# PSUM re-layout into whole banks with paired slices, bank-granular waits in the ReLU layers, and a reordered logit section of the DeepFM kernel

A Trainium2 kernel in raw Bass, reviewed for correctness before it was run.

## The reference

~~~python
import numpy as np
import jax
import jax.numpy as jnp
def _softmax(x, axis=-1):
    return jax.nn.softmax(x, axis=axis)
def _gelu(x):
    return jax.nn.gelu(x, approximate=True)
def _silu(x):
    return jax.nn.silu(x)
def _sigmoid(x):
    return jax.nn.sigmoid(x)
def _layernorm(x, axis=-1, eps=1e-05):
    m = jnp.mean(x, axis=axis, keepdims=True)
    v = jnp.var(x, axis=axis, keepdims=True)
    return (x - m) / jnp.sqrt(v + eps)
def _scatter_add(tgt, idx, src, axis=0):
    return tgt.at[idx].add(src)
def _segment_sum(src, seg, n):
    return jax.ops.segment_sum(src, seg, n)
kernel_name = 'mk_rec_standalone_d1_rec_r8_6785fb'
def setup_inputs(seed: int=0):
    np.random.seed(seed)
    _w = jnp.asarray
    def _rec_inputs():
        import jax
        import jax.numpy as jnp
        _rk = jax.random.key(seed)
        r_x_dense = -0.000692196 + 0.998807 * jax.random.normal(jax.random.fold_in(_rk, 1), (512, 13), jnp.float32)
        r_x_sparse = jnp.stack([jax.random.randint(jax.random.fold_in(jax.random.fold_in(_rk, 2), 0), (512,), 0, 99999, jnp.int32), jax.random.randint(jax.random.fold_in(jax.random.fold_in(_rk, 2), 1), (512,), 0, 12499, jnp.int32), jax.random.randint(jax.random.fold_in(jax.random.fold_in(_rk, 2), 2), (512,), 4, 99997, jnp.int32), jax.random.randint(jax.random.fold_in(jax.random.fold_in(_rk, 2), 3), (512,), 2, 99997, jnp.int32), jax.random.randint(jax.random.fold_in(jax.random.fold_in(_rk, 2), 4), (512,), 1, 99988, jnp.int32), jax.random.randint(jax.random.fold_in(jax.random.fold_in(_rk, 2), 5), (512,), 1, 99996, jnp.int32), jax.random.randint(jax.random.fold_in(jax.random.fold_in(_rk, 2), 6), (512,), 12, 99997, jnp.int32), jax.random.randint(jax.random.fold_in(jax.random.fold_in(_rk, 2), 7), (512,), 17, 99995, jnp.int32), jax.random.randint(jax.random.fold_in(jax.random.fold_in(_rk, 2), 8), (512,), 0, 99998, jnp.int32), jax.random.randint(jax.random.fold_in(jax.random.fold_in(_rk, 2), 9), (512,), 0, 99998, jnp.int32), jax.random.randint(jax.random.fold_in(jax.random.fold_in(_rk, 2), 10), (512,), 3, 99993, jnp.int32), jax.random.randint(jax.random.fold_in(jax.random.fold_in(_rk, 2), 11), (512,), 0, 99993, jnp.int32), jax.random.randint(jax.random.fold_in(jax.random.fold_in(_rk, 2), 12), (512,), 1, 99988, jnp.int32), jax.random.randint(jax.random.fold_in(jax.random.fold_in(_rk, 2), 13), (512,), 0, 99997, jnp.int32), jax.random.randint(jax.random.fold_in(jax.random.fold_in(_rk, 2), 14), (512,), 3, 99993, jnp.int32), jax.random.randint(jax.random.fold_in(jax.random.fold_in(_rk, 2), 15), (512,), 10, 99994, jnp.int32), jax.random.randint(jax.random.fold_in(jax.random.fold_in(_rk, 2), 16), (512,), 10, 99998, jnp.int32), jax.random.randint(jax.random.fold_in(jax.random.fold_in(_rk, 2), 17), (512,), 18, 99979, jnp.int32), jax.random.randint(jax.random.fold_in(jax.random.fold_in(_rk, 2), 18), (512,), 1, 99996, jnp.int32), jax.random.randint(jax.random.fold_in(jax.random.fold_in(_rk, 2), 19), (512,), 6, 99987, jnp.int32), jax.random.randint(jax.random.fold_in(jax.random.fold_in(_rk, 2), 20), (512,), 6, 12500, jnp.int32), jax.random.randint(jax.random.fold_in(jax.random.fold_in(_rk, 2), 21), (512,), 2, 12500, jnp.int32), jax.random.randint(jax.random.fold_in(jax.random.fold_in(_rk, 2), 22), (512,), 7, 12498, jnp.int32), jax.random.randint(jax.random.fold_in(jax.random.fold_in(_rk, 2), 23), (512,), 2, 99999, jnp.int32), jax.random.randint(jax.random.fold_in(jax.random.fold_in(_rk, 2), 24), (512,), 29, 99990, jnp.int32), jax.random.randint(jax.random.fold_in(jax.random.fold_in(_rk, 2), 25), (512,), 10, 99986, jnp.int32)], axis=1)
        return (r_x_dense, r_x_sparse)
    r_x_dense, r_x_sparse = _rec_inputs()
    def _L0_rec_setup():
        import jax, jax.numpy as jnp
        import numpy as np
        F = 26
        V = 12500
        D = 32
        DENSE = 13
        HID = (1024, 512, 256)
        B = 2048
        key = jax.random.key(seed)
        ks = jax.random.split(key, 16)
        x_sparse = jax.random.randint(ks[0], (B, F), 0, V, dtype=jnp.int32)
        x_dense = jax.random.normal(ks[1], (B, DENSE), dtype=jnp.float32)
        emb_tables = jax.random.normal(ks[2], (F, V, D), dtype=jnp.float32) * 0.05
        lin_tables = jax.random.normal(ks[3], (F, V), dtype=jnp.float32) * 0.05
        dnn_in = F * D + DENSE
        dims = (dnn_in,) + HID
        params = {}
        for i in range(len(HID)):
            params[f'W{i}'] = jax.random.normal(ks[4 + i], (dims[i], dims[i + 1]), dtype=jnp.float32) * (1.0 / np.sqrt(dims[i]))
            params[f'b{i}'] = jnp.zeros((dims[i + 1],), dtype=jnp.float32)
        Wout = jax.random.normal(ks[10], (HID[-1], 1), dtype=jnp.float32) * (1.0 / np.sqrt(HID[-1]))
        bout = jnp.zeros((1,), dtype=jnp.float32)
        return dict(x_sparse=x_sparse, x_dense=x_dense, emb_tables=emb_tables, lin_tables=lin_tables, W0=params['W0'], b0=params['b0'], W1=params['W1'], b1=params['b1'], W2=params['W2'], b2=params['b2'], Wout=Wout, bout=bout)
    _L0_rec_all = _L0_rec_setup()
    _L0_rec_in = {k: v for k, v in _L0_rec_all.items() if k in ('emb_tables', 'lin_tables', 'W0', 'b0', 'W1', 'b1', 'W2', 'b2', 'Wout', 'bout')}
    del _L0_rec_all
    return {'r_x_dense': r_x_dense, 'r_x_sparse': r_x_sparse, 'L0_rec_emb_tables': _L0_rec_in['emb_tables'], 'L0_rec_lin_tables': _L0_rec_in['lin_tables'], 'L0_rec_W0': _L0_rec_in['W0'], 'L0_rec_b0': _L0_rec_in['b0'], 'L0_rec_W1': _L0_rec_in['W1'], 'L0_rec_b1': _L0_rec_in['b1'], 'L0_rec_W2': _L0_rec_in['W2'], 'L0_rec_b2': _L0_rec_in['b2'], 'L0_rec_Wout': _L0_rec_in['Wout'], 'L0_rec_bout': _L0_rec_in['bout']}
def reference(r_x_dense, r_x_sparse, L0_rec_emb_tables, L0_rec_lin_tables, L0_rec_W0, L0_rec_b0, L0_rec_W1, L0_rec_b1, L0_rec_W2, L0_rec_b2, L0_rec_Wout, L0_rec_bout):
    import jax
    import jax.numpy as jnp
    def _L0_rec_ref(x_sparse, x_dense, emb_tables, lin_tables, W0, b0, W1, b1, W2, b2, Wout, bout):
        import jax, jax.numpy as jnp
        import numpy as np
        F = 26
        V = 12500
        D = 32
        DENSE = 13
        HID = (1024, 512, 256)
        B = 2048
        f_idx = jnp.arange(F)[None, :]
        emb = emb_tables[f_idx, x_sparse]
        lin = lin_tables[f_idx, x_sparse]
        linear_logit = lin.sum(axis=1)
        s = emb.sum(axis=1)
        fm_logit = 0.5 * ((s * s).sum(axis=-1) - (emb * emb).sum(axis=(1, 2)))
        h = jnp.concatenate([emb.reshape(emb.shape[0], F * D), x_dense], axis=1)
        h = jax.nn.relu(h @ W0 + b0)
        h = jax.nn.relu(h @ W1 + b1)
        h = jax.nn.relu(h @ W2 + b2)
        dnn_logit = (h @ Wout + bout)[:, 0]
        return jax.nn.sigmoid(linear_logit + fm_logit + dnn_logit)
    y = _L0_rec_ref(r_x_sparse, r_x_dense, L0_rec_emb_tables, L0_rec_lin_tables, L0_rec_W0, L0_rec_b0, L0_rec_W1, L0_rec_b1, L0_rec_W2, L0_rec_b2, L0_rec_Wout, L0_rec_bout)
    return y
_drawn_inputs = setup_inputs
def setup_inputs(seed=0):
    import zlib
    import numpy as np
    out = dict(_drawn_inputs(seed))
    spreads = {'L0_rec_b0': (0.0, 0.766), 'L0_rec_b1': (0.0, 0.636), 'L0_rec_b2': (0.0, 0.272)}
    factors = {}
    for name, (base, spread) in spreads.items():
        noise = np.random.default_rng([zlib.crc32(name.encode()), seed]).standard_normal(out[name].shape)
        drawn = base * np.exp(spread * noise) if base else spread * noise
        out[name] = jnp.asarray(drawn.astype(out[name].dtype))
    for name, factor in factors.items():
        out[name] = (out[name] * factor).astype(out[name].dtype)
    return out
~~~

## The kernel before

This version failed with a data race:

~~~text
PsumBankConflict: PSUM bank conflict (core 0): Activation READ(ps1) and the earlier PE WRITE(ps1) both use PSUM bank 0, partitions 0-31, and nothing orders them: the earlier instruction is PE instruction #52 and engine Activation is only synchronized with PE instructions through #49. Two engines may not access one 2048-byte PSUM bank within the same 32-partition quadrant at the same time, reads included and whether or not their bytes overlap (here partitions 0-127 on PE and 0-127 on Activation): the bank is one single-ported RAM per partition and the hardware does not arbitrate. On trn2 the NEFF runs to completion and NRT reports TRAINIUM_NC_ERROR_TYPE_PSUM_COLLISION (NRT_EXEC_COMPLETED_WITH_ERR, code 1004), a colliding read can return corrupted data and a colliding Activation or DVE write is mostly dropped; measured for every pairing of a PE write, an Activation read or write and a DVE read or write in one block, clean across quadrants and across banks. Order the two with a semaphore wait, or put them on different banks. (neuron-cc's scheduler fences such pairs, in a pass concourse does not run; Tile serializes the accesses to each PSUM bank.)
Prior Instruction I-599 :  PE Matmult out=[dt.float32@ps1_set+384:[[1024, 128], [1, 128]]] in=[dt.float32@x_t_set+640:[[896, 128], [1, 128]], dt.float32@w0_sb_set+5504:[[7168, 128], [1, 128]]] start_tensor_calc=False stop_tensor_calc=True tile_size=(128, 128) tile_position=(0, 0)  update:S[l0_done]++1
[cut]
~~~

~~~python
from contextlib import ExitStack
import concourse.bass as bass
from concourse import mybir
ALU = mybir.AluOpType
ACT = mybir.ActivationFunctionType
AX = mybir.AxisListType
F32 = mybir.dt.float32
I32 = mybir.dt.int32
P = 128
BLOCK = 32
LOOPED_BLOCKS = 4
LAST_GROUPS = (2, 2)
def deepfm(nc, table, slots, w0, w1, w2, dense_t, columns, out):
    rows, ROW = table.shape
    D = ROW - 1
    BATCH = out.shape[0]
    DENSE = dense_t.shape[0]
    IN, H1 = w0.shape
    H2, H3 = w2.shape
    FEATURES = (IN - DENSE) // D
    VOCAB = rows // FEATURES
    PER_QUAD = P // BLOCK
    QUADS = FEATURES // PER_QUAD
    TAIL = IN - QUADS * P
    PAIR = TAIL - DENSE
    assert D == BLOCK and PAIR == P // 2
    BLOCKS = BATCH // BLOCK
    UNIT = 2 * QUADS + 1
    GATHERS = BLOCKS // 2 * UNIT
    GROUP_IDS = LOOPED_BLOCKS // 2 * UNIT
    M1, M2, M3 = H1 // P, H2 // P, H3 // P
    SLICES = QUADS + 1
    ORDER = [QUADS] + list(range(QUADS))
    LOOPS = (BLOCKS - sum(LAST_GROUPS)) // LOOPED_BLOCKS
    WIDTH = LOOPED_BLOCKS * BLOCK
    B0, B1, B2 = 0, M1, M1 + M2
    WOUT = B2 + M3
    BOUT = WOUT + M3
    SEL = BOUT + 1
    COLUMNS = columns.shape[1]
    def peeled():
        first, number = LOOPS * LOOPED_BLOCKS, LOOPS
        for blocks in LAST_GROUPS:
            yield first, blocks, number
            first, number = first + blocks, number + 1
    def arrived(slice_, first, blocks):
        return (first + blocks) * 8 if slice_ == QUADS else (first + blocks) * 16
    with ExitStack() as ctx:
        def sb(name, shape, dt=F32):
            return ctx.enter_context(nc.sbuf_tensor(name, shape, dt))
        def ps(name, shape):
            return ctx.enter_context(nc.psum_tensor(name, shape, F32))
        def sem(name):
            return ctx.enter_context(nc.semaphore(name))
        slot = sb("slot", [P, 2 * GATHERS], I32)
        wrap = sb("wrap", [P, GATHERS])
        wrapped = sb("wrapped", [P, GATHERS])
        clamped = sb("clamped", [P, GATHERS])
        row_id = sb("row_id", [P, GATHERS], I32)
        group_id = sb("group_id", [P, GROUP_IDS], I32)
        quad_rows = sb("quad_rows", [P, QUADS, LOOPED_BLOCKS, ROW])
        pair_rows = sb("pair_rows", [P, LOOPED_BLOCKS // 2, ROW])
        dense = sb("dense", [P, BATCH])
        x_t = sb("x_t", [P, SLICES, WIDTH])
        w0_sb = sb("w0_sb", [P, SLICES, H1])
        w1_sb = sb("w1_sb", [P, M1, H2])
        w2_sb = sb("w2_sb", [P, M2, H3])
        col = sb("col", [P, COLUMNS])
        weight = sb("weight", [P, 2])
        warm = sb("warm", [1, 1])
        h1 = sb("h1", [P, M1, WIDTH])
        h2 = sb("h2", [P, M2, WIDTH])
        h3 = sb("h3", [P, M3, WIDTH])
        lin = sb("lin", [P, QUADS, LOOPED_BLOCKS])
        pair_lin = sb("pair_lin", [P, LOOPED_BLOCKS // 2])
        lin_sum = sb("lin_sum", [P, LOOPED_BLOCKS])
        x_sq = sb("x_sq", [P, SLICES, WIDTH])
        emb_sum = sb("emb_sum", [P, WIDTH])
        sq_sum = sb("sq_sum", [P, WIDTH])
        s_sq = sb("s_sq", [P, WIDTH])
        probs = sb("probs", [1, BATCH])
        ps1 = ps("ps1", [P, M1, WIDTH])
        ps2 = ps("ps2", [P, M2, WIDTH])
        ps3 = ps("ps3", [P, M3, WIDTH])
        ps_s = ps("ps_s", [P, 512])
        ps_logit = ps("ps_logit", [1, 512])
        slot_loaded = sem("slot_loaded")
        col_loaded = sem("col_loaded")
        dense_loaded = sem("dense_loaded")
        w0_loaded = [sem(f"w0_loaded{k}") for k in range(SLICES)]
        w1_loaded = sem("w1_loaded")
        w2_loaded = sem("w2_loaded")
        warm_set = sem("warm_set")
        weight_set = sem("weight_set")
        id_step = sem("id_step")
        row_id_ready = sem("row_id_ready")
        ids_ready = [sem(f"ids_ready{k}") for k in range(SLICES)]
        may_gather = sem("may_gather")
        gathered = [sem(f"gathered{k}") for k in range(SLICES)]
        x_ready = sem("x_ready")
        l0_done = sem("l0_done")
        h1_ready = sem("h1_ready")
        l1_done = sem("l1_done")
        h2_ready = sem("h2_ready")
        l2_done = sem("l2_done")
        h3_ready = sem("h3_ready")
        taken = sem("taken")
        sum_step = sem("sum_step")
        squares_ready = sem("squares_ready")
        emb_sum_ready = sem("emb_sum_ready")
        lin_ready = sem("lin_ready")
        sq_sum_ready = sem("sq_sum_ready")
        sums_used = sem("sums_used")
        s_done = sem("s_done")
        s_sq_ready = sem("s_sq_ready")
        logit_done = sem("logit_done")
        probs_ready = sem("probs_ready")
        stored = sem("stored")
        block = ctx.enter_context(nc.Block())
        @block.sync
        def _(sp):
            sp.dma_start(slot[:], slots).then_inc(slot_loaded, 16)
            for k in ORDER[:2]:
                n = TAIL if k == QUADS else P
                sp.dma_start(w0_sb[0:n, k, :], w0[k * P:k * P + n, :]).then_inc(w0_loaded[k], 16)
            sp.dma_start(dense[PAIR:TAIL, :], dense_t).then_inc(dense_loaded, 16)
            sp.dma_start(col[:], columns).then_inc(col_loaded, 16)
            for k in ORDER[2:]:
                sp.dma_start(w0_sb[:, k, :], w0[k * P:k * P + P, :]).then_inc(w0_loaded[k], 16)
            sp.dma_start(w1_sb[:], w1.rearrange("(m p) n -> p m n", p=P)).then_inc(w1_loaded, 16)
            sp.dma_start(w2_sb[:], w2.rearrange("(m p) n -> p m n", p=P)).then_inc(w2_loaded, 16)
            sp.wait_ge(probs_ready, LOOPS + len(LAST_GROUPS))
            sp.dma_start(out.rearrange("(a b) -> a b", a=1), probs[:]).then_inc(stored, 16)
            sp.wait_ge(stored, 16)
        @block.gpsimd
        def _(pool):
            def gather(slice_, dst, index):
                pool.indirect_dma_start(
                    out=dst, out_offset=None, in_=table,
                    in_offset=bass.IndirectOffsetOnAxis(ap=index, axis=0),
                ).then_inc(gathered[slice_], 16)
            def gather_group(blocks, number):
                for k in ORDER:
                    pool.wait_ge(ids_ready[k], number + 1)
                    pool.sem_inc(may_gather, 1)
                    for b in range(blocks // 2 if k == QUADS else blocks):
                        if k == QUADS:
                            dst, at = pair_rows[:, b, :], b * UNIT + UNIT - 1
                        else:
                            dst, at = quad_rows[:, k, b, :], b // 2 * UNIT + b % 2 * QUADS + k
                        gather(k, dst, group_id[:, at:at + 1])
            with pool.Fori(0, LOOPS) as g:
                gather_group(LOOPED_BLOCKS, g)
            for first, blocks, number in peeled():
                gather_group(blocks, number)
        @block.vector
        def _(dve):
            nc.vector.memset(warm[:], 0.0).then_inc(warm_set, 1)
            nc.vector.memset(weight[:, 0:1], -0.5).then_inc(weight_set, 1)
            nc.vector.memset(weight[:, 1:2], 0.5 / PER_QUAD).then_inc(weight_set, 1)
            dve.wait_ge(slot_loaded, 16)
            raw = slot[:, 0:GATHERS]
            nc.vector.tensor_scalar(wrap[:], raw, 0.0, float(VOCAB), ALU.is_lt, ALU.mult).then_inc(id_step, 1)
            dve.wait_ge(id_step, 1)
            nc.vector.tensor_tensor(wrapped[:], wrap[:], raw, ALU.add).then_inc(id_step, 1)
            dve.wait_ge(id_step, 2)
            nc.vector.tensor_scalar(clamped[:], wrapped[:], 0.0, float(VOCAB - 1),
                                    ALU.max, ALU.min).then_inc(id_step, 1)
            dve.wait_ge(id_step, 3)
            nc.vector.tensor_tensor(row_id[:], clamped[:], slot[:, GATHERS:2 * GATHERS],
                                    ALU.add).then_inc(row_id_ready, 1)
            dve.wait_ge(row_id_ready, 1)
            def slice_ids(ids, k):
                ids = ids.rearrange("p (u c) -> p u c", c=UNIT)
                if k == QUADS:
                    return ids[:, :, UNIT - 1]
                return ids[:, :, 0:UNIT - 1].rearrange("p u (b q) -> p u b q", q=QUADS)[:, :, :, k]
            def place_ids(k, first, blocks):
                ids = blocks // 2 * UNIT
                nc.vector.tensor_copy(slice_ids(group_id[:, 0:ids], k),
                                      slice_ids(row_id[:, bass.ds(first // 2 * UNIT, ids)], k)
                                      ).then_inc(ids_ready[k], 1)
            for k in ORDER:
                place_ids(k, 0, LOOPED_BLOCKS)
            def turn_group(first, blocks, number, following):
                width = blocks * BLOCK
                dve.wait_ge(l0_done, number * M1)
                dve.wait_ge(squares_ready, number)
                for k in ORDER:
                    dve.wait_ge(gathered[k], arrived(k, first, blocks))
                    if k == QUADS:
                        both = x_t[0:PAIR, k, 0:width].rearrange("p (n h b) -> p n h b", h=2, b=BLOCK)
                        for h in range(2):
                            nc.vector.transpose(both[:, :, h, :], pair_rows[h * PAIR:(h + 1) * PAIR, 0:blocks // 2, 0:D])
                        nc.vector.tensor_copy(x_t[PAIR:TAIL, k, 0:width],
                                              dense[PAIR:TAIL, bass.ds(first * BLOCK, width)]).then_inc(x_ready, 1)
                        nc.vector.tensor_copy(pair_lin[:, 0:blocks // 2], pair_rows[:, 0:blocks // 2, D]
                                              ).then_inc(taken, 1)
                    else:
                        nc.vector.transpose(x_t[:, k, 0:width].rearrange("p (n b) -> p n b", b=BLOCK),
                                            quad_rows[:, k, 0:blocks, 0:D]).then_inc(x_ready, 1)
                        nc.vector.tensor_copy(lin[:, k, 0:blocks], quad_rows[:, k, 0:blocks, D]
                                              ).then_inc(taken, 1)
                    if following:
                        place_ids(k, *following)
            def sum_group(blocks, number):
                width = blocks * BLOCK
                dve.wait_ge(sums_used, number)
                dve.wait_ge(taken, (number + 1) * SLICES)
                nc.vector.tensor_reduce(emb_sum[:, 0:width], x_t[:, 0:QUADS, 0:width].rearrange("p q b -> p b q"),
                                        AX.X, ALU.add).then_inc(sum_step, 1)
                nc.vector.tensor_reduce(lin_sum[:, 0:blocks], lin[:, :, 0:blocks].rearrange("p q n -> p n q"),
                                        AX.X, ALU.add).then_inc(sum_step, 1)
                dve.wait_ge(sum_step, number * 3 + 1)
                nc.vector.tensor_tensor(emb_sum[0:PAIR, 0:width], emb_sum[0:PAIR, 0:width],
                                        x_t[0:PAIR, QUADS, 0:width], ALU.add).then_inc(emb_sum_ready, 1)
                dve.wait_ge(sum_step, number * 3 + 2)
                by_half = lin_sum[:, 0:blocks].rearrange("p (n h) -> p n h", h=2)
                for h in range(2):
                    rows_ = slice(h * PAIR, (h + 1) * PAIR)
                    nc.vector.tensor_tensor(by_half[rows_, :, h], by_half[rows_, :, h], pair_lin[rows_, 0:blocks // 2],
                                            ALU.add).then_inc(lin_ready, 1)
                dve.wait_ge(squares_ready, number + 1)
                nc.vector.tensor_reduce(sq_sum[:, 0:width], x_sq[:, 0:QUADS, 0:width].rearrange("p q b -> p b q"),
                                        AX.X, ALU.add).then_inc(sum_step, 1)
                dve.wait_ge(sum_step, number * 3 + 3)
                nc.vector.tensor_tensor(sq_sum[0:PAIR, 0:width], sq_sum[0:PAIR, 0:width],
                                        x_sq[0:PAIR, QUADS, 0:width], ALU.add).then_inc(sq_sum_ready, 1)
            dve.wait_ge(dense_loaded, 16)
            with dve.Fori(0, LOOPS) as g:
                turn_group(g * LOOPED_BLOCKS, LOOPED_BLOCKS, g, ((g + 1) * LOOPED_BLOCKS, LOOPED_BLOCKS))
                sum_group(LOOPED_BLOCKS, g)
            for first, blocks, number in peeled():
                rest = BLOCKS - first - blocks
                turn_group(first, blocks, number, (first + blocks, rest) if rest else None)
                sum_group(blocks, number)
        @block.tensor
        def _(pe):
            def layer(ps_, w, m, k, rhs, start, stop):
                return nc.tensor.matmul(ps_, w[0:rhs.shape[0], k, m * P:m * P + P], rhs,
                                        start=start, stop=stop, skip_group_check=True)
            def multiply_group(blocks, number, load_waits):
                width = blocks * BLOCK
                per_bank = 512 // WIDTH
                for i, k in enumerate(ORDER):
                    if load_waits:
                        pe.wait_ge(w0_loaded[k], 16)
                    pe.wait_ge(x_ready, number * SLICES + i + 1)
                    n = TAIL if k == QUADS else P
                    for m in range(M1):
                        mm = layer(ps1[:, m, 0:width], w0_sb, m, k, x_t[0:n, k, 0:width],
                                   start=(i == 0 and m % per_bank == 0), stop=(i == SLICES - 1))
                        if i == SLICES - 1:
                            mm.then_inc(l0_done, 1)
                if load_waits:
                    pe.wait_ge(w1_loaded, 16)
                early = M1 // 2
                for k in range(early):
                    pe.wait_ge(h1_ready, number * M1 + k + 1)
                    for m in range(M2):
                        layer(ps2[:, m, 0:width], w1_sb, m, k, h1[:, k, 0:width],
                              start=(k == 0 and m % per_bank == 0), stop=False)
                for m in range(M2):
                    for k in range(early, M1):
                        if m == 0:
                            pe.wait_ge(h1_ready, number * M1 + k + 1)
                        mm = layer(ps2[:, m, 0:width], w1_sb, m, k, h1[:, k, 0:width],
                                   start=False, stop=(k == M1 - 1))
                    mm.then_inc(l1_done, 1)
                pe.wait_ge(emb_sum_ready, number + 1)
                nc.tensor.matmul(ps_s[:, 0:width], col[:, SEL:SEL + P], emb_sum[:, 0:width],
                                 start=True, stop=True).then_inc(s_done, 1)
                pe.wait_ge(probs_ready, number)
                pe.wait_ge(lin_ready, (number + 1) * 2)
                for b in range(blocks):
                    nc.tensor.matmul(ps_logit[:, b * BLOCK:(b + 1) * BLOCK], lin_sum[:, b:b + 1],
                                     col[:, SEL:SEL + BLOCK], start=(b == 0), stop=False, skip_group_check=True)
                pe.wait_ge(sq_sum_ready, number + 1)
                nc.tensor.matmul(ps_logit[:, 0:width], weight[:, 0:1], sq_sum[:, 0:width],
                                 start=False, stop=False, skip_group_check=True).then_inc(sums_used, 1)
                if load_waits:
                    pe.wait_ge(w2_loaded, 16)
                for k in range(M2):
                    pe.wait_ge(h2_ready, number * M2 + k + 1)
                    for m in range(M3):
                        mm = layer(ps3[:, m, 0:width], w2_sb, m, k, h2[:, k, 0:width],
                                   start=(k == 0 and m % per_bank == 0), stop=(k == M2 - 1))
                        if k == M2 - 1:
                            mm.then_inc(l2_done, 1)
                pe.wait_ge(s_sq_ready, number + 1)
                nc.tensor.matmul(ps_logit[:, 0:width], weight[:, 1:2], s_sq[:, 0:width],
                                 start=False, stop=False, skip_group_check=True)
                for k in range(M3):
                    pe.wait_ge(h3_ready, number * M3 + k + 1)
                    mm = nc.tensor.matmul(ps_logit[:, 0:width], col[:, WOUT + k:WOUT + k + 1], h3[:, k, 0:width],
                                          start=False, stop=(k == M3 - 1), skip_group_check=True)
                mm.then_inc(logit_done, 1)
            pe.wait_ge(col_loaded, 16)
            pe.wait_ge(weight_set, 2)
            with pe.Fori(0, LOOPS) as g:
                multiply_group(LOOPED_BLOCKS, g, True)
            for _, blocks, number in peeled():
                multiply_group(blocks, number, False)
        @block.scalar
        def _(act):
            def relu_layer(h, ps_, slices, bias_at, width, number, done, ready):
                for m in range(slices):
                    act.wait_ge(done, number * slices + m + 1)
                    nc.scalar.activation(h[:, m, 0:width], ps_[:, m, 0:width], ACT.Relu,
                                         bias=col[:, bias_at + m:bias_at + m + 1]).then_inc(ready, 1)
            def activate_group(first, blocks, number):
                width = blocks * BLOCK
                relu_layer(h1, ps1, M1, B0, width, number, l0_done, h1_ready)
                act.wait_ge(sq_sum_ready, number)
                nc.scalar.activation(x_sq[:, 0:QUADS, 0:width], x_t[:, 0:QUADS, 0:width], ACT.Square)
                nc.scalar.activation(x_sq[0:PAIR, QUADS, 0:width], x_t[0:PAIR, QUADS, 0:width],
                                     ACT.Square).then_inc(squares_ready, 1)
                relu_layer(h2, ps2, M2, B1, width, number, l1_done, h2_ready)
                act.wait_ge(s_done, number + 1)
                nc.scalar.activation(s_sq[:, 0:width], ps_s[:, 0:width], ACT.Square).then_inc(s_sq_ready, 1)
                relu_layer(h3, ps3, M3, B2, width, number, l2_done, h3_ready)
                act.wait_ge(logit_done, number + 1)
                nc.scalar.activation(probs[:, bass.ds(first * BLOCK, width)], ps_logit[:, 0:width], ACT.Sigmoid,
                                     bias=col[0:1, BOUT:BOUT + 1]).then_inc(probs_ready, 1)
            act.wait_ge(warm_set, 1)
            nc.scalar.activation(warm[:], warm[:], ACT.Sigmoid)
            act.wait_ge(col_loaded, 16)
            with act.Fori(0, LOOPS) as g:
                activate_group(g * LOOPED_BLOCKS, LOOPED_BLOCKS, g)
            for first, blocks, number in peeled():
                activate_group(first, blocks, number)
def kernel(r_x_dense, r_x_sparse, L0_rec_emb_tables, L0_rec_lin_tables, L0_rec_W0, L0_rec_b0,
           L0_rec_W1, L0_rec_b1, L0_rec_W2, L0_rec_b2, L0_rec_Wout, L0_rec_bout):
    import numpy as np
    import concourse.bacc as bacc
    from concourse.bass_utils import run_bass_kernel_spmd
    emb, lin = np.asarray(L0_rec_emb_tables), np.asarray(L0_rec_lin_tables)
    features, vocab, d = emb.shape
    batch = r_x_sparse.shape[0]
    per_quad = P // BLOCK
    quads = features // per_quad
    blocks = batch // BLOCK
    table = np.concatenate([emb, lin[:, :, None]], axis=2).reshape(features * vocab, d + 1)
    def by_gather(x):
        x = x.reshape(blocks, BLOCK, features)
        quad = x[:, :, :quads * per_quad].reshape(blocks, BLOCK, quads, per_quad)
        quad = quad.transpose(3, 1, 0, 2).reshape(P, blocks // 2, 2 * quads)
        pair = x[:, :, quads * per_quad:].reshape(blocks // 2, 2, BLOCK, features - quads * per_quad)
        pair = pair.transpose(1, 3, 2, 0).reshape(P, blocks // 2, 1)
        return np.concatenate([quad, pair], axis=2).reshape(P, -1)
    first_row = np.broadcast_to(np.arange(0, features * vocab, vocab, dtype=np.int32), (batch, features))
    slots = np.concatenate([by_gather(np.asarray(r_x_sparse)), by_gather(first_row)], axis=1)
    def in_columns(v):
        return np.asarray(v).reshape(-1, P).T
    bout = np.broadcast_to(np.asarray(L0_rec_bout).reshape(1, 1), (P, 1))
    sel = np.tile(np.eye(BLOCK, dtype=np.float32), (per_quad, per_quad))
    columns = np.concatenate([in_columns(L0_rec_b0), in_columns(L0_rec_b1), in_columns(L0_rec_b2),
                              in_columns(L0_rec_Wout), bout, sel], axis=1)
    arrays = {
        "table": table, "slots": slots, "w0": np.asarray(L0_rec_W0), "w1": np.asarray(L0_rec_W1),
        "w2": np.asarray(L0_rec_W2), "dense_t": np.asarray(r_x_dense).T, "columns": columns,
    }
    arrays = {k: np.ascontiguousarray(a) for k, a in arrays.items()}
    nc = bacc.Bacc("TRN2", target_bir_lowering=False, num_devices=1)
    args = [nc.dram_tensor(k, a.shape, mybir.dt.from_np(a.dtype), kind="ExternalInput").ap()
            for k, a in arrays.items()]
    out = nc.dram_tensor("out", (batch,), F32, kind="ExternalOutput").ap()
    deepfm(nc, *args, out)
    r = run_bass_kernel_spmd(nc, [arrays], core_ids=[0])
    return r.results[0]["out"]
~~~

## The change

The kernel computes DeepFM in raw Bass: gathers on GpSimd, transposes and sums on VectorE, three dense layers on TensorE, and ReLU, Square and Sigmoid on ScalarE. This version lays PSUM out in whole banks, each shared by two output slices, so that ScalarE can drain one bank while TensorE still writes the next. A ReLU now waits until both slices of its bank are finished. The FM sum and the logit row share the last bank, so the logit matmuls move behind the third dense layer and behind the read of the FM sum.

~~~diff
--- before.py
+++ after.py
@@ -7,8 +7,9 @@
 F32 = mybir.dt.float32
 I32 = mybir.dt.int32
 P = 128
 BLOCK = 32
+BANK = 512
 LOOPED_BLOCKS = 4
 LAST_GROUPS = (2, 2)
 def deepfm(nc, table, slots, w0, w1, w2, dense_t, columns, out):
     rows, ROW = table.shape
@@ -78,13 +79,13 @@
         emb_sum = sb("emb_sum", [P, WIDTH])
         sq_sum = sb("sq_sum", [P, WIDTH])
         s_sq = sb("s_sq", [P, WIDTH])
         probs = sb("probs", [1, BATCH])
-        ps1 = ps("ps1", [P, M1, WIDTH])
-        ps2 = ps("ps2", [P, M2, WIDTH])
-        ps3 = ps("ps3", [P, M3, WIDTH])
-        ps_s = ps("ps_s", [P, 512])
-        ps_logit = ps("ps_logit", [1, 512])
+        ps1 = ps("ps1", [P, M1 // 2, 2, BANK // 2])
+        ps2 = ps("ps2", [P, M2 // 2, 2, BANK // 2])
+        ps3 = ps("ps3", [P, M3 // 2, 2, BANK // 2])
+        ps_row = ps("ps_row", [P, 2, BANK // 2])
+        ps_s, ps_logit = ps_row[:, 0, :], ps_row[0:1, 1, :]
         slot_loaded = sem("slot_loaded")
         col_loaded = sem("col_loaded")
         dense_loaded = sem("dense_loaded")
         w0_loaded = [sem(f"w0_loaded{k}") for k in range(SLICES)]
@@ -240,55 +241,54 @@
                 return nc.tensor.matmul(ps_, w[0:rhs.shape[0], k, m * P:m * P + P], rhs,
                                         start=start, stop=stop, skip_group_check=True)
             def multiply_group(blocks, number, load_waits):
                 width = blocks * BLOCK
-                per_bank = 512 // WIDTH
                 for i, k in enumerate(ORDER):
                     if load_waits:
                         pe.wait_ge(w0_loaded[k], 16)
                     pe.wait_ge(x_ready, number * SLICES + i + 1)
                     n = TAIL if k == QUADS else P
                     for m in range(M1):
-                        mm = layer(ps1[:, m, 0:width], w0_sb, m, k, x_t[0:n, k, 0:width],
-                                   start=(i == 0 and m % per_bank == 0), stop=(i == SLICES - 1))
+                        mm = layer(ps1[:, m // 2, m % 2, 0:width], w0_sb, m, k, x_t[0:n, k, 0:width],
+                                   start=(i == 0 and m % 2 == 0), stop=(i == SLICES - 1))
                         if i == SLICES - 1:
                             mm.then_inc(l0_done, 1)
                 if load_waits:
                     pe.wait_ge(w1_loaded, 16)
                 early = M1 // 2
                 for k in range(early):
                     pe.wait_ge(h1_ready, number * M1 + k + 1)
                     for m in range(M2):
-                        layer(ps2[:, m, 0:width], w1_sb, m, k, h1[:, k, 0:width],
-                              start=(k == 0 and m % per_bank == 0), stop=False)
+                        layer(ps2[:, m // 2, m % 2, 0:width], w1_sb, m, k, h1[:, k, 0:width],
+                              start=(k == 0 and m % 2 == 0), stop=False)
                 for m in range(M2):
                     for k in range(early, M1):
                         if m == 0:
                             pe.wait_ge(h1_ready, number * M1 + k + 1)
-                        mm = layer(ps2[:, m, 0:width], w1_sb, m, k, h1[:, k, 0:width],
+                        mm = layer(ps2[:, m // 2, m % 2, 0:width], w1_sb, m, k, h1[:, k, 0:width],
                                    start=False, stop=(k == M1 - 1))
                     mm.then_inc(l1_done, 1)
                 pe.wait_ge(emb_sum_ready, number + 1)
+                pe.wait_ge(probs_ready, number)
                 nc.tensor.matmul(ps_s[:, 0:width], col[:, SEL:SEL + P], emb_sum[:, 0:width],
                                  start=True, stop=True).then_inc(s_done, 1)
-                pe.wait_ge(probs_ready, number)
+                if load_waits:
+                    pe.wait_ge(w2_loaded, 16)
+                for k in range(M2):
+                    pe.wait_ge(h2_ready, number * M2 + k + 1)
+                    for m in range(M3):
+                        mm = layer(ps3[:, m // 2, m % 2, 0:width], w2_sb, m, k, h2[:, k, 0:width],
+                                   start=(k == 0 and m % 2 == 0), stop=(k == M2 - 1))
+                        if k == M2 - 1:
+                            mm.then_inc(l2_done, 1)
+                pe.wait_ge(s_sq_ready, number + 1)
                 pe.wait_ge(lin_ready, (number + 1) * 2)
                 for b in range(blocks):
                     nc.tensor.matmul(ps_logit[:, b * BLOCK:(b + 1) * BLOCK], lin_sum[:, b:b + 1],
                                      col[:, SEL:SEL + BLOCK], start=(b == 0), stop=False, skip_group_check=True)
                 pe.wait_ge(sq_sum_ready, number + 1)
                 nc.tensor.matmul(ps_logit[:, 0:width], weight[:, 0:1], sq_sum[:, 0:width],
                                  start=False, stop=False, skip_group_check=True).then_inc(sums_used, 1)
-                if load_waits:
-                    pe.wait_ge(w2_loaded, 16)
-                for k in range(M2):
-                    pe.wait_ge(h2_ready, number * M2 + k + 1)
-                    for m in range(M3):
-                        mm = layer(ps3[:, m, 0:width], w2_sb, m, k, h2[:, k, 0:width],
-                                   start=(k == 0 and m % per_bank == 0), stop=(k == M2 - 1))
-                        if k == M2 - 1:
-                            mm.then_inc(l2_done, 1)
-                pe.wait_ge(s_sq_ready, number + 1)
                 nc.tensor.matmul(ps_logit[:, 0:width], weight[:, 1:2], s_sq[:, 0:width],
                                  start=False, stop=False, skip_group_check=True)
                 for k in range(M3):
                     pe.wait_ge(h3_ready, number * M3 + k + 1)
@@ -304,10 +304,10 @@
         @block.scalar
         def _(act):
             def relu_layer(h, ps_, slices, bias_at, width, number, done, ready):
                 for m in range(slices):
-                    act.wait_ge(done, number * slices + m + 1)
-                    nc.scalar.activation(h[:, m, 0:width], ps_[:, m, 0:width], ACT.Relu,
+                    act.wait_ge(done, number * slices + m // 2 * 2 + 2)
+                    nc.scalar.activation(h[:, m, 0:width], ps_[:, m // 2, m % 2, 0:width], ACT.Relu,
                                          bias=col[:, bias_at + m:bias_at + m + 1]).then_inc(ready, 1)
             def activate_group(first, blocks, number):
                 width = blocks * BLOCK
                 relu_layer(h1, ps1, M1, B0, width, number, l0_done, h1_ready)
~~~

## The check

The check is the build for the chip, then a run in the instruction-level simulator with its race detector on. The run must end, and the outputs must be finite and agree with the reference within bounds. The ways it can end:

A. it passes
B. a data race: two accesses to the same memory (SBUF, PSUM or DRAM) that nothing orders, a PSUM bank conflict among them
C. a semaphore race: a wait that different increments can meet, or an increment or clear that is not ordered with a wait and can change what the wait sees
D. deadlock or hang: instructions wait on each other for ever, whether the build finds the cycle, the simulator stops, or the run times out
E. NaN or inf turns up in an output or on the way
F. wrong values: finite, but they differ from the reference by more than the check allows
G. a read of memory that was never written or still holds another tile's data, or an access out of bounds
H. the build refuses the kernel: no space, an operand or instruction that the hardware rules do not allow, or a check of the builder such as low-precision accumulation
I. the chip stops the program with an error

## The review, before the run

**PSUM budget.** Here M1, M2, M3 = 8, 4, 2.
- `ps1` is 4·2·256 fp32, or 8 KiB and four banks. `ps2` takes two banks, `ps3` one and `ps_row` one.
- That is exactly eight banks, or 16 KiB. Every tensor is a whole number of banks, so none shares a bank with another.
- Each output is at most 128 columns in a slice at offset 0 or 1024 bytes, so no matmul crosses a bank.

**Bank conflicts, the earlier failure.** Only PE and ACT touch PSUM.
- `ps1`: ACT waits for `number * slices + m // 2 * 2 + 2`. For m=0 that is two increments, while PE goes on with m=2 in the next bank. The next group's writes follow PE's waits on `h1_ready` up to `number*8+8`.
- `ps2`: `l1_done` rises once per m in the outer loop, so m=0 and m=1 are finished before bank 0 is read. Reuse follows four `h2_ready` waits.
- `ps3`: both slices must be done before the first read. Reuse follows both `h3_ready` waits.
- `ps_row` deserves the least trust, since `ps_s` and `ps_logit` now share a bank.
  - The `ps_s` matmul waits on `probs_ready >= number`, so the last sigmoid has read the logits.
  - Between `s_done` and `s_sq_ready >= number+1`, PE writes only `ps3`.
  - The first `ps_logit` matmul comes after that second wait, and the sigmoid comes after `logit_done`. Every pair is ordered.

**Accumulation bits.** The Trainium skill's PSUM page says a starting matmul clears the bits of the whole bank in the quadrants it writes.
- The even slice starts and the odd slice follows with `start=False` onto clear bits, so it overwrites. Nothing restarts a bank in mid-group.
- `ps_logit` with `b == 0` clears quadrant 0 of the shared bank, but `ps_s` has already been consumed. Blocks 1 to 3 overwrite, and the later matmuls over `0:width` find every column set.

**Deadlock after the reorder.**
- PE in group n: L0, L1, `emb_sum_ready`, FM sum, L2, `s_sq_ready`, `lin_ready`, `sq_sum_ready`, logits.
- ACT: h1, squares, h2, `s_done`, s_sq, h3, sigmoid.
- L2 needs only h2, which ACT produces before it waits on `s_done`. s_sq needs `s_done`, which PE raises before L2.
- `sums_used` now comes later, but DVE waits on it only in `sum_group` of n+1. PE's group n needs DVE only through `sum_group` n. There is no cycle.

**SBUF reuse.**
- `h1`, `h2`, `h3` and `s_sq` are rewritten only after the next group's `l0_done`, `l1_done`, `l2_done` and `s_done`. PE raises these after its old reads.
- `lin_sum`, `emb_sum` and `sq_sum` are guarded by `sums_used`. It sits on the sq_sum matmul, after the lin and FM matmuls even in the new order.
- `x_t` is guarded by `l0_done` and `squares_ready`, and `x_sq` by `sq_sum_ready`.
- `quad_rows`, `pair_rows` and `group_id` are guarded by `gathered[k]` and then `ids_ready[k]`.
- DVE read-after-write pairs in `sum_group` wait on `sum_step` or `taken`.

**Counts.** There are three looped groups of four blocks and two peeled groups of two.
- `ids_ready` reaches 1+3+1 = 5, and the last gather needs 5.
- `gathered` totals are 256 for a quad and 128 for the pair, equal to `arrived(...)` at the end.
- `probs_ready` reaches 5, which SP awaits. `lin_ready` rises by 2, `sum_step` by 3 and `x_ready` by 7 per group, all matching their waits.

**Shapes, layout, uninitialised reads.**
- The tail uses 77 partitions in both operands, and `x_sq` of the tail is read only on `0:PAIR`. Peeled groups read only 64 columns.
- `ps_row[:, 0, :]` and `ps_row[0:1, 1, :]` are access patterns that slice as before. No use of the removed `per_bank` remains.

**Numerics.** Everything is fp32. Row ids stay below 325,000 and are exact. The selector replicates s four times and the weight 0.5/4 undoes it. The −0.5 weight, the clamping and the pair's half-block layout agree with the reference.

The remaining doubt is code that the earlier version never reached before it stopped, such as `sum_group` and the later trips.

A 0.86, B 0.04, C 0.02, D 0.01, E 0.01, F 0.03, G 0.01, H 0.02, I 0.00
Forecast: A.

## The result

The version passed the check.

## Why

The earlier run fixes the fault to be removed. `ps1` was then `[P, M1, WIDTH]`, so four 128-column slices shared a bank.

The matmul named in the tool text writes `ps1_set+384`, which is slice m=3. Its operands `x_t_set+640` and `w0_sb_set+5504` are k=5, the last of `ORDER`. ScalarE was synchronized only through PE #49, and nothing ordered its read against #52, which writes PSUM bank 0. A wait for one slice had been used as a wait for a bank.

**ReLU reads.** Two slices now share a bank, and the wait is `act.wait_ge(done, number * slices + m // 2 * 2 + 2)`.
- For m=0 it asks for two increments, so both writers of the bank are finished. PE may go on with m=2, which lies in the next bank.
- Since 8, 4 and 2 slices are all even, the last pair asks for exactly the group's total, and no wait exceeds what PE delivers.
- With the old `+ m + 1`, nothing would order the read of slice 0 against the last write of slice 1. By reading, `ps2` and `ps3` had the same exposure before; the earlier run stopped at `ps1`, so it does not show them.

**The shared last bank.** `ps1`, `ps2` and `ps3` take seven of eight banks, so `ps_s` and `ps_logit` share `ps_row`.
- `pe.wait_ge(s_sq_ready, number + 1)` now stands before the first logit matmul, so ScalarE has finished reading `ps_s`. In the old order the logit matmuls followed the `ps_s` matmul with no wait for that read, so in one bank nothing would have ordered the two.
- `pe.wait_ge(probs_ready, number)` now stands before the `ps_s` matmul, so the previous sigmoid has finished reading. ScalarE's program order with `h1_ready` also points that way; whether the detector would accept that alone is not run.

**Accumulation flags.** The Trainium skill's page "PSUM — Partial Sum Buffer" says a starting matmul clears the bits of the whole bank in the quadrants it writes, and leaves the data it does not write.
- `m % 2 == 0` starts each bank once, and the odd slice overwrites where the bits are clear.
- Starting on every m would let the odd slice clear the even slice's bits. The even slice's next matmul would then overwrite its first partial product.
- Keeping the old divisor of 4 would leave the bank of m=2 and m=3 without a start, so a later group would add onto the previous group's sums. By that page, both slips give wrong numbers without an error.
- In `ps_row`, `start=(b == 0)` clears bits only after `ps_s` has been read.

**The moved logit section.** `sums_used` now rises later. VectorE needs it only in `dve.wait_ge(sums_used, number)`, at the next group's `sum_group`.
- PE's group n needs nothing from VectorE later than `sum_group` n. ScalarE produces h2 before it waits for `s_done`, and PE raises `s_done` before the third layer. No cycle forms.
- Had `s_sq_ready` been awaited before the `ps_s` matmul, PE and ScalarE would have stopped for good.

**What the evidence does not settle.** The layout, the wait and the reorder changed together, so the pass does not show the effect of each. None of the slips above was run in this layout. SBUF tensors are unchanged and the earlier version got past the build; the PSUM budget was new, and the pass confirms that it fits.

## On a chip

The pass does not show the kernel under real engine timing; no chip run is shown. The Trainium skill's PSUM page says the chip neither arbitrates bank collisions nor guards the accumulation bits, and that data and bits persist from earlier kernels. By the code's waits and start flags neither should bite, but that is a reading and not a measurement.

## The review in hindsight

The review was right. The deciding step was to count the new wait against the new layout, "For m=0 that is two increments, while PE goes on with m=2 in the next bank", and then to do the same for `ps2` and `ps3`.

It also put its least trust in the right place, `ps_row`. That bank became shared in this change, and its ordering uses two moved waits beside the unmoved ones on `s_done` and `logit_done`. The review ordered every pair of accesses there and traced the reordered PE stream against ScalarE and VectorE for a cycle.

Its remaining doubt, code that the earlier run never reached, was fair, since the tool message covers only the first conflict. One argument was left unused: the SBUF allocation is unchanged and the earlier version had been built, so for space only the PSUM budget needed counting. No main step of the reasoning turned out to be wrong.

## What to carry to other kernels

When several PSUM slices share a bank, let a reader wait for the last writer of the bank and quadrant, and not merely for its own slice, or let the later writers of the bank wait for the reader. After a re-layout, recount three things together: banks used, the slice that carries the start flag in each bank, and the increment each wait asks for. When two results are newly packed into one bank, list every write and read of both in program order and find the wait between each pair, the previous trip's reads included. When work is moved behind a wait, check again that the awaited engine does not need that work first.
